# A change to a kernel

A Trainium2 kernel in raw Bass. Each change is traced through the code before it is run; then its result is given, and at the end why.

## The inputs

From the reference program:

~~~python
kernel_name = 'mk_audio_tower_d4_tok_audfeat256_r4_5cafc8'
~~~

The reference program's inputs, by name, type and shape:

~~~text
x: float32 [16, 1536, 64]
L0_tok_ln_g: float32 [64]
L0_tok_ln_b: float32 [64]
L0_tok_Wq: float32 [64, 64]
L0_tok_bq: float32 [64]
L0_tok_Wk: float32 [64, 64]
L0_tok_bk: float32 [64]
L0_tok_Wv: float32 [64, 64]
L0_tok_bv: float32 [64]
L0_tok_Wo: float32 [64, 64]
L0_tok_bo: float32 [64]
L0_attn_alpha: float32 [1]
L0_attn_dyt_w: float32 [64]
L0_attn_dyt_b: float32 [64]
L0_attn_w_in: float32 [128, 64]
L0_attn_b_in: float32 [128]
L0_attn_w_q: float32 [1, 128]
L0_attn_b_q: float32 [1]
L0_attn_w_k: float32 [1, 128]
L0_attn_b_k: float32 [1]
L0_attn_A: float32 [16, 16]
L0_attn_Bp: float32 [1, 1, 16]
L0_attn_Cp: float32 [128, 16]
L0_attn_conv_w: float32 [128, 1, 4]
L0_attn_w_out: float32 [64, 128]
L0_attn_b_out: float32 [64]
L0_ffn_sW1: float32 [64, 64]
L0_ffn_sb1: float32 [64]
L0_ffn_sW2: float32 [64, 128]
L0_ffn_sb2: float32 [128]
L0_ffn_sW3: float32 [128, 64]
L0_ffn_sb3: float32 [64]
L0_ffn_eW1: float32 [4, 64, 128]
L0_ffn_eb1: float32 [4, 128]
L0_ffn_eW2: float32 [4, 128, 64]
L0_ffn_eb2: float32 [4, 64]
L0_ffn_eW3: float32 [4, 64, 64]
L0_ffn_eb3: float32 [4, 64]
L0_ffn_gW: float32 [64, 4]
L0_ffn_gb: float32 [4]
L1_attn_w_qkv: float32 [192, 64]
L1_attn_w_proj: float32 [64, 64]
L1_attn_b_proj: float32 [64]
L1_attn_temperature: float32 [1]
L1_ffn_gamma: float32 [64]
L1_ffn_beta: float32 [64]
L1_ffn_Wr: float32 [64, 8]
L1_ffn_br: float32 [8]
L1_ffn_W1: float32 [8, 64, 128]
L1_ffn_b1: float32 [8, 128]
L1_ffn_W2: float32 [8, 128, 64]
L1_ffn_b2: float32 [8, 64]
L2_attn_Wq: float32 [64, 64]
L2_attn_Wk: float32 [64, 64]
L2_attn_Wv: float32 [64, 64]
L2_ffn_ln1_w: float32 [64]
L2_ffn_ln2_w: float32 [64]
L2_ffn_wq: float32 [64, 64]
L2_ffn_wk: float32 [32, 64]
L2_ffn_wv: float32 [32, 64]
L2_ffn_wo: float32 [64, 64]
L2_ffn_router_w: float32 [8, 64]
L2_ffn_w1: float32 [8, 170, 64]
L2_ffn_w2: float32 [8, 64, 170]
L2_ffn_w3: float32 [8, 170, 64]
L3_attn_Wq: float32 [64, 64]
L3_attn_bq: float32 [64]
L3_attn_Wk: float32 [64, 64]
L3_attn_bk: float32 [64]
L3_attn_Wv: float32 [64, 64]
L3_attn_bv: float32 [64]
L3_attn_scale: float32 [1]
L3_ffn_gate_w: float32 [64, 16]
L3_ffn_gate_b: float32 [16]
L3_ffn_w1: float32 [16, 64, 128]
L3_ffn_b1: float32 [16, 128]
L3_ffn_w2: float32 [16, 128, 64]
L3_ffn_b2: float32 [16, 64]
L3_ffn_gamma: float32 [64]
L3_ffn_beta: float32 [64]
~~~

## The kernel

This version passes the check below. Parts that the changes do not touch are left out, as marked.

~~~python
from contextlib import ExitStack
import concourse.bass as bass
from concourse import mybir
F32 = mybir.dt.float32
BF16 = mybir.dt.bfloat16
U32 = mybir.dt.uint32
ALU = mybir.AluOpType
ACT = mybir.ActivationFunctionType
AX = mybir.AxisListType
P = 128
CLIPS, ROWS, DIM = 16, 1536, 64
TOK = ROWS // 3
NT = TOK // P
LANES = 2
TURNS = CLIPS // LANES
HEADS, HD = 8, 8
EPS = 1e-5
# ... lines 18 to 61 left out
    at, out = 0, {}
# ... lines 63 to 67 left out
WHOLE_AT, WHOLE_N = offsets(WHOLE)
# ... lines 69 to 76 left out
    at, out = 0, []
# ... lines 78 to 83 left out
class Signal:
    def __init__(self, name, sem, known, noted):
        self.name, self.sem, self.known, self.noted, self.count = name, sem, known, noted, 0
    def inc(self, *event):
        self.count += 1
        self.noted[(self.name, event)] = self.count
        return self.sem, 1
    def at(self, *event):
        assert not self.known or (self.name, event) in self.known, (self.name, event)
        return self.sem, self.known.get((self.name, event), 1)
class Banks:
# ... lines 95 to 117 left out
    def filled(self, *key):
        slot, uses, _ = self.where(key)
        return self.filled_sems[slot], uses
# ... lines 121 to 123 left out
    def read(self, *key):
        slot, _, readers = self.where(key)
        return self.freed_sems[slot], max(readers, 1)
class Halves(Banks):
    def __init__(self, name, pairs, single, filled, freed, known, noted):
        self.pairs, self.single = pairs, single
        self.name, self.known, self.noted, self.order = name, known, noted, []
        self.filled_sems, self.freed_sems = filled, freed
        self.count = 2 * len(pairs) + 1
        self.place, self.last, self.at = {}, {}, 0
        uses, sums, at = [0] * self.count, [0] * self.count, 0
# ... lines 135 to 140 left out
    def next(self, at, width):
        while width == 2 and (at % self.count % 2 or at % self.count == self.count - 1):
            at += 1
        return at % self.count, at + width
# ... lines 145 to 149 left out
        bank, self.at = self.next(self.at, width)
# ... lines 151 to 168 left out
def finish(eng, instruction, sig, *event):
    if isinstance(sig, Banks):
        instruction.then_inc(*sig.free(*event))
        eng.wait_ge(*sig.read(*event))
    else:
        instruction.then_inc(*sig.inc(*event))
        eng.wait_ge(sig.sem, sig.count)
def audio_tower(nc, x, wsplit, wwhole, wbias, skew, out, known, noted):
    ctx = ExitStack()
    with ctx:
        def sb(name, shape, dt=F32):
            return ctx.enter_context(nc.sbuf_tensor(name, shape, dt))
        def semaphore(name):
            return ctx.enter_context(nc.semaphore(name))
        turn_sems = []
        def turn_semaphore(name):
            turn_sems.append(semaphore(name))
            return turn_sems[-1]
        def signal(name):
            return Signal(name, turn_semaphore(name), known, noted)
# ... lines 189 to 191 left out
        pair = Halves("pair", pair_t, turned_t, [turn_semaphore(f"half{i}_filled") for i in range(7)],
                      [turn_semaphore(f"half{i}_freed") for i in range(7)], known, noted)
# ... lines 194 to 209 left out
        identb = sb("identb", [P, P], BF16)
# ... lines 211 to 213 left out
        minus_half = sb("minus_half", [P, 12])
# ... lines 215 to 223 left out
        def W(name, rows=P, a=0, b=None):
            at, n = WHOLE_AT[name]
            if at >= KEPT:
                return lanes[0].arena[0:rows, at - KEPT:at - KEPT + n]
            return whole[0:rows, at + a:at + (n if b is None else b)]
# ... lines 229 to 233 left out
        class Lane:
            def __init__(self, n):
# ... lines 236 to 238 left out
                self.h, self.base, self.normed = [rows[:, 256 * k:256 * k + 256].rearrange("p (t d) -> p t d", t=NT)
                                                  for k in range(3)]
                self.small = rows[:, 768:1536].rearrange("p (a t e) -> p a t e", a=12, t=NT)
                self.stat = sb(f"stat_{n}", [P, 4, 12])
                self.xt0 = sb(f"xt0_{n}", [P, 3, 512], BF16)
                self.v64 = sb(f"v64_{n}", [P, NT, 65])
# ... lines 245 to 251 stand in the diff
                self.qs = part(0, 1024).rearrange("p (a c) -> p a c", a=2)
                self.ks = part(1024, 2048).rearrange("p (a c) -> p a c", a=4)
                self.v = part(4096, 2 * NT * 72).rearrange("p (s t h d) -> p s t h d", s=2, t=NT, h=8)
                self.hid = part(0, 4096).rearrange("p (a c) -> p a c", a=8)
# ... lines 256 to 265 stand in the diff
                self.xt = [self.xt0[:, :, :]] + [rows[:, 768 * k:768 * k + 768].bitcast(BF16).rearrange("p (a c) -> p a c", a=3)
                                                 for k in range(2)]
        prob_t = sb("prob_t", [P, 4096])
        lanes = [Lane(n) for n in range(LANES)]
        kern = prob_t[0:NST, 3072:3072 + SKEW]
# ... lines 271 to 274 left out
        y_t = lanes[0].arena[:, 4096:6144].rearrange("p (a c) -> p a c", a=2)
        mc_t = sb("mc_t", [P, 2, NT, P])
        q2_t = sb("q2_t", [P, 2, 512])
        prob = [prob_t[:, 1024 * k:1024 * k + 1024] for k in range(4)]
        o_t = sb("o_t", [P, 2, 512])
        recip16 = sb("recip16", [P, NT, 4])
# ... lines 281 to 286 stand in the diff
        staged = [semaphore("staged0"), semaphore("staged1")]
        placed = semaphore("placed")
        packed = [semaphore("packed0"), semaphore("packed1")]
        set_v = start_signal("set_v")
# ... lines 291 to 296 stand in the diff
        go = {e: semaphore(f"go_{e}") for e in ("pe", "act", "dve", "pool")}
        clip_loaded = [semaphore(f"clip_loaded{n}") for n in range(LANES)]
        def next_turn(eng, name):
# ... lines 300 to 306 stand in the diff
        var_ready = signal("var_ready")
        rstd_ready = signal("rstd_ready")
# ... lines 309 to 314 stand in the diff
        prob_used = signal("prob_used")
        att_ready = signal("att_ready")
        act_req = signal("act_req")
        act_rsp = signal("act_rsp")
        pe_req = signal("pe_req")
        gates_ready = signal("gates_ready")
        hid_a = signal("hid_a")
        hid_p = signal("hid_p")
        hid_used = signal("hid_used")
        acc_copied = signal("acc_copied")
        out_ready = signal("out_ready")
# ... lines 326 to 337 left out
        ATT = {
            "tok": [(n, src, g) for n in range(LANES) for src in range(2) for g in range(2)],
# ... lines 340 to 342 left out
        PIECES = {
            "tok": [("q", 0), ("k", 0), ("v", 1), ("k", 1), ("v", 2)],
# ... lines 345 to 347 left out
        LATER = {"tok": 2, "l1": 1, "causal": 0}
        def strip(h):
            return slice(32 * h, 32 * h + 32)
        ORDER = {
            "tok": ("e0 m1 t e3 m2 e1 m3 m0 e2 w", "m1 m3 e2 o m0 w e0 e3 m2 e1", "s m1 m0 e3 e2 e0 e1 m3 w m2", "e0 m1 e2 m3 m0 e1 w e3 m2"),
            "l1": ("e0 m1 t e3 m2 e1 m3 m0 e2 w", "m1 m3 e2 o m0 w e0 e3 m2 e1", "c s m1 m0 e3 e2 e0 e1 m3 w m2", "e0 m1 e2 m3 m0 e1 w e3 m2"),
            "causal": ("m0 e2 m1 e3 M0 M1 E2 E3 t w m2 e0 m3 e1 M2 M3 E0 E1", "m0 e2 m1 e3 M0 M1 E2 E3 w m2 e0 m3 e1 M2 M3 E0 E1 o",
# ... lines 355 to 360 stand in the diff
            return [int(entry[1]) for entry in order if entry[0] == name]
        def first(st, name, tile, h):
            return h == strips_in_turn(st, name, tile)[0]
        def last(st, name, tile):
            return strips_in_turn(st, name, tile)[-1]
        def run_schedule(st, do):
            units = len(ATT[st])
            for step in range(4 * units + 8):
                if step % max(LATER[st], 1) == 0 and step // max(LATER[st], 1) < len(PIECES[st]) and "h" in do:
                    if LATER[st]:
                        do["h"](lanes[1], PIECES[st][step // LATER[st]])
                for name, *strip_no in ORDER[st][step % 4]:
                    k = step - LATE[name]
                    if name in do and 0 <= k < 4 * units:
                        if name in "mMeEw":
                            do[name](k // 4, k % 4, *map(int, strip_no))
# ... lines 377 to 382 stand in the diff
                T = 1 << k
                n = min(T, TOPK - T)
                pe.wait_ge(*set_v.at("power", k))
                pe.matmul(pair_t[0][0:NST, 0:n], power_t[:, :], kern[:, 0:n], start=True, stop=True)
                pe.matmul(pair_t[1][0:NST, 0:NST], power_t[:, :], power[:, :], start=True, stop=True)
# ... lines 388 to 403 stand in the diff
            def project(st, L, what, src, w, tiles=2):
                ps = pair.take(pe, st, L.n, what)
                for j in range(tiles):
                    mm = mm3(pe, ps[:, j * 512:(j + 1) * 512], SW(*w[j]), L.xt[src])
                mm.then_inc(*pair.fill(st, L.n, what))
# ... lines 409 to 421 left out
            def piece(st, L, what):
                if what[0] == "own":
                    wait_xt(st, L.n, 0)
                    return own_scores(st, L)
                src = {"q": 0, "k": what[1] + 1, "v": what[1]}[what[0]] if st == "tok" else 0
                wait_xt(st, L.n, src)
                if what[0] == "v":
                    values(st, L, what[1], dict(tok="t_v", l1="l1_v", causal="c_v")[st], 32 if st == "causal" else 64)
                elif st == "causal":
                    project(st, L, what, 0, [("c_" + what[0],), ("c_" + what[0] + "s",)])
                else:
                    w = ("t_" if st == "tok" else "l1_") + what[0]
                    project(st, L, what, src, [(w, 128 * g, 128 * g + 128) for g in range(2)])
            def attention(st):
# ... lines 436 to 461 left out
                def turn_maxima(i):
                    if st == "l1":
                        pe.wait_ge(*maxima_ready.at(st, i))
                    else:
                        pe.wait_ge(*pair.read(st, i, "m", 3, last(st, "m", 3)))
# ... lines 467 to 486 left out
                def weigh(i, jt):
                    n, src, g = units[i]
                    L = lanes[n]
                    pe.wait_ge(*pair.read(st, i, "e", jt, last(st, "e", jt)))
# ... lines 491 to 501 left out
                    mm.then_inc(*prob_used.inc(st, i, jt))
# ... lines 503 to 511 left out
                run_schedule(st, dict(h=lambda L, what: piece(st, L, what), m=scores, M=scores_diagonal, t=turn_maxima, e=shifted,
                                      E=shifted_diagonal, w=weigh, s=turn_outputs))
# ... lines 514 to 613 left out
            def ffn0(L):
# ... lines 615 to 649 left out
                pe.matmul(heads_t[L.half, :], f0_w3[:, 1, :], L.att[:, 1, :], start=False, stop=True).then_inc(*hid_used.inc(st, n, 0))
                yield
                out_rows(st, L)
            def ffn_relu(st, L, g, E, w1, w2, sel):
# ... lines 654 to 670 left out
                for a in range(E // 2):
# ... lines 672 to 678 left out
                    pe.matmul(heads_t[L.half, :], W(w2, P, e * 64 + 64, e * 64 + 128), L.hid[:, e % 8 + 1, :], start=False,
                              stop=e + 2 == E).then_inc(*hid_used.inc(st, n, a))
# ... lines 681 to 755 left out
            def ffn2(L):
# ... lines 757 to 778 left out
                for a in range(-(-NC2 // 2)):
                    two = range(2 * a, min(2 * a + 2, NC2))
# ... lines 781 to 789 left out
                    mm.then_inc(*hid_used.inc(st, n, a))
# ... lines 791 to 799 left out
            with pe.Fori(0, TURNS) as turn:
                for st in STAGES:
                    if st not in ATT:
                        in_turn([dict(sparse=sparse, ffn0=ffn0, l2=l2_attn, ffn2=ffn2, l3=l3_attn, ffn1=ffn1, ffn3=ffn3)[st](L)
                                 for L in lanes])
                    else:
                        in_turn([turn_all(st, L) for L in lanes])
                        attention(st)
                        in_turn([out_heads(st, L, {"tok": "t_wo", "l1": "l1_wo", "causal": "c_wo"}[st]) for L in lanes])
                next_turn(pe, "pe")
        @block.scalar
        def _(act):
            def copy(o, i, scale=1.0):
                return act.activation(o, i, ACT.Copy, scale=scale)
            act.wait_ge(loaded, 160)
            act.activation(sig_c[:, :], W("a_Cp"), ACT.Sigmoid).then_inc(*set_a.inc("c"))
            act.activation(sig_b[:, :], W("a_BpT", NST), ACT.Sigmoid).then_inc(*set_a.inc("b"))
            act.wait_ge(*set_v.at("sel"))
            copy(sel0[:, :, :].rearrange("p a (j d) -> p (a j) d", j=2), sel8s[:, 0:4].unsqueeze(2).broadcast_to([P, 4, 64]))
            copy(sel1[:, :, :], sel8s[:, :].unsqueeze(2).broadcast_to([P, 8, P]))
            copy(sel2[:, :, :], sel8s[:, :].unsqueeze(2).broadcast_to([P, 8, HID]))
# ... lines 821 to 831 stand in the diff
                    copy(L.xt[src][:, 0:2, :].rearrange("p a b -> p (a b)"), ps[:, 0:1024]).then_inc(*pair.free(st, L.n, "turn", src))
            def attention(st):
                units = ATT[st]
                def exponentials(i, jt, h):
# ... lines 836 to 843 left out
                def shift(i):
                    if st == "l1":
                        n, _, g = units[i]
                        S, mine = lanes[n].small, slice(4 * g, 4 * g + 4)
                        act.wait_ge(*act_req.at(st, i))
                        act.activation(S[:, 4:6, :, mine], S[:, 2:4, :, mine], ACT.Exp).then_inc(*act_rsp.inc(st, i))
# ... lines 850 to 854 left out
                for L in lanes[0:1 if LATER[st] else 2]:
                    for what in PIECES[st]:
                        piece(st, L, what)
# ... lines 858 to 861 left out
            def piece(st, L, what):
                if what[0] in ("v", "own") or st == "causal":
                    return
                act.wait_ge(*pair.filled(st, L.n, what))
                ps = pair.view(st, L.n, what)
                for g in range(2):
                    a = 2 * what[1] + g
                    if what[0] == "k":
                        o, bias, scale = L.ks[:, a, :], t_bks[:, g:g + 1] if st == "tok" else kone3[:, 0:1], 1.0
                    else:
                        o, bias, scale = L.qs[:, a, :], t_bqs[:, g:g + 1] if st == "tok" else 0.0, 0.125 if st == "tok" else l1_qscale[:, 0:1]
                    i = act.activation(o, ps[:, g * 512:(g + 1) * 512], ACT.Identity, bias=bias, scale=scale)
                i.then_inc(*pair.free(st, L.n, what))
            def sparse(L):
                st, n = "sparse", L.n
                act.wait_ge(*act_req.at(st, n, "tanh"))
                act.activation(L.normed[:, 0:NT, :], L.base[:, :, :], ACT.Tanh, scale=W("a_alpha")).then_inc(*act_rsp.inc(st, n, "tanh"))
# ... lines 879 to 885 left out
                i.then_inc(*act_rsp.inc(st, n, "soft"))
# ... lines 887 to 891 left out
            def small_exp(st, L, tag, o, i):
                act.wait_ge(*act_req.at(st, L.n, tag))
                act.activation(o, i, ACT.Exp).then_inc(*act_rsp.inc(st, L.n, tag))
# ... lines 895 to 899 left out
            def acc_out(st, L, last):
                act.wait_ge(*hid_used.at(st, L.n, last))
                copy(L.att[L.half, 2, :], heads_t[L.half, :]).then_inc(*acc_copied.inc(st, L.n))
# ... lines 903 to 989 left out
            def ffn2(L):
                st, n = "ffn2", L.n
                def first(c):
                    rows = min(P, 8 * HID - P * c)
                    act.wait_ge(*pair.filled(st, n, "h", c))
                    act.activation(L.hid[0:rows, c % 8, :], pair.view(st, n, "h", c)[0:rows, 0:512], ACT.Silu).then_inc(*hid_a.inc(st, n, c))
# ... lines 996 to 1013 left out
            with act.Fori(0, TURNS) as turn:
                for st in STAGES:
                    if st not in ATT:
                        in_turn([dict(sparse=sparse, ffn0=ffn0, ffn1=ffn1, l2=l2, ffn2=ffn2, l3=l3, ffn3=ffn3)[st](L)
                                 for L in lanes])
                    else:
                        in_turn([features(st, L, 3 if st == "tok" else 1) for L in lanes])
                        attention(st)
# ... lines 1022 to 1035 stand in the diff
                    in_turn([stage(st, L) for L in lanes])
# ... lines 1037 to 1043 stand in the diff
                sp.dma_start(rope[32 * h:32 * h + 16, :, :].rearrange("p a c -> p (a c)"), wwhole[0:16, at:at + 1024]).then_inc(loaded, 16)
                sp.dma_start(rope[32 * h + 16:32 * h + 32, :, :].rearrange("p a c -> p (a c)"), wwhole[96:112, at:at + 1024]).then_inc(loaded, 16)
            split0, packed0 = SPLIT_AT["t_v"][0], CHIP_AT["t_v"][0]
            for c in range(-(-CHIP_N // CHUNK)):
                a, b = c * CHUNK, min((c + 1) * CHUNK, CHIP_N)
                if c < 2:
                    for name in ("t_q", "t_k", "l1_q", "l1_k") if c == 0 else ("c_q", "c_k", "c_qs", "c_ks"):
                        o, i = CHIP_AT[name][0] - a, SPLIT_AT[name][0]
                        if c == 0:
                            heads = wsplit[:, i:i + 512].rearrange("p (g m j c) -> p g j m c", g=2, m=2, j=2)[:, :, :, :, 0:32]
                            for g in range(2):
                                for j in range(2):
                                    sp.dma_start(f_t[:, 0, o + 128 * g + 64 * j:o + 128 * g + 64 * j + 64].rearrange("p (m c) -> p m c", m=2),
                                                 heads[:, g, j, :, :]).then_inc(packed[0], 16)
                        else:
                            sp.dma_start(f_t[:, 1, o:o + 128].rearrange("p (h c) -> p h c", h=4),
                                         wsplit[:, i:i + 512].rearrange("p (h c) -> p h c", h=4)[:, :, 0:32]).then_inc(packed[1], 16)
                    if c == 1:
                        sp.dma_start(f_t[:, 1, packed0 - a:b - a], wsplit[:, split0:split0 + b - packed0]).then_inc(packed[1], 16)
                else:
                    sp.wait_ge(*set_v.at("free", c))
                    sp.dma_start(f_t[:, c % 2, 0:b - a], wsplit[:, split0 + a - packed0:split0 + b - packed0]).then_inc(staged[c % 2], 16)
            at, be = WHOLE_AT["f0_w3"][0], WHOLE_AT["f0_be2"][0]
            for j in range(2):
                sp.dma_start(f0_w3[64 * j:64 * j + 64, 0:2, :],
                             wwhole[0:64, at:at + 256].rearrange("p (a j d) -> p j a d", a=2, j=2)[:, j, :, :]).then_inc(placed, 16)
                sp.dma_start(f0_be2x[64 * j:64 * j + 64, :], wwhole[0:64, be:be + 4]).then_inc(placed, 16)
            sp.dma_start(f0_w3[:, 2, :], wwhole[:, at + 256:at + 320]).then_inc(placed, 16)
            at = WHOLE_AT["f2_w2"][0]
            for c, k, row, r, m in PIECES2:
                sp.dma_start(f2_w2[row:row + m, c, :], wwhole[r:r + m, at + 64 * k:at + 64 * k + 64]).then_inc(placed, 16)
            sp.wait_ge(*set_v.at("cleared"))
            for st, name, experts, step in (("ffn0", "f0_b3", 5, 8), ("ffn1", "f1_b2", 8, 8), ("ffn3", "f3_b2", 16, 16)):
                at, c = BIAS_AT[name][0], BIAS_COLS[st]
                for k in range(3):
                    sp.dma_start(bias_t[step * k:step * k + experts, c:c + 64],
                                 wbias[0:1, at:at + 64 * experts].rearrange("o (e d) -> (o e) d", d=64)).then_inc(placed, 16)
            sp.wait_ge(*set_v.at("kernels"))
            sp.dma_start(skew.rearrange("n (s t) -> n s t", t=SKEW), kern[:, :].unsqueeze(1).broadcast_to([NST, P, SKEW]))\
                .then_inc(skew_done, 16)
# ... lines 1084 to 1093 stand in the diff
                    sp.wait_ge(*out_ready.at(L.n))
# ... lines 1095 to 1111 stand in the diff
            def step(i):
                finish(dve, i, v_step)
            def stride(i):
                i.then_inc(*v_step.inc())
                count = v_step.count
                yield
                dve.wait_ge(v_step.sem, count)
            def bcast(a, shape, axis=2):
                return a.unsqueeze(axis).broadcast_to(shape)
            QB, KB = WHOLE_AT["t_bq"][0] - KEPT, WHOLE_AT["t_bk"][0] + 4 - KEPT
            def start(i, *event):
                finish(dve, i, set_v, *(event or ("step", set_v.count)))
# ... lines 1124 to 1163 left out
            ):
                i.then_inc(*set_v.inc("const", set_v.count))
            for L in lanes:
                dve.memset(L.gp[:, :, :], 0.0).then_inc(*set_v.inc("const", set_v.count))
                dve.memset(L.v64[:, :, 64:65], 1.0).then_inc(*set_v.inc("const", set_v.count))
            dve.wait_ge(set_v.sem, set_v.count)
            start(dve.tensor_reduce(kone3[:, 0:3], W("ident").rearrange("p (h c) -> p c h", h=4)[:, MAX_ROW:MAX_ROW + 3, :], AX.X, ALU.add))
            for h in range(4):
                r, m = strip(h), h % 2
                start(dve.tensor_scalar(t_bqs[r, :], lanes[0].arena[r, QB + m:QB + 4:2], 0.125, None, ALU.mult))
                start(dve.tensor_scalar(t_bks[r, :], lanes[0].arena[r, KB + m:KB + 4:2], kone3[r, 0:1], None, ALU.add))
# ... lines 1175 to 1179 left out
                start(dve.tensor_copy(f0_be2[64 * j:64 * j + 64, :], f0_be2x[64 * j:64 * j + 64, j:4:2]))
            left = y_t[0:64, 0, 0:192]
            start(dve.tensor_copy(bias_p[:, 0, :], bias_t))
            start(dve.tensor_tensor(left, bias_t, bias_p[:, 0, :], ALU.subtract))
            start(dve.tensor_copy(bias_p[:, 1, :], left))
# ... lines 1185 to 1190 stand in the diff
                    step(dve.tensor_scalar(L.stat[:, 1, 0:T], L.stat[:, 0, 0:T], 1.0 / DIM, None, ALU.mult))
                    step(dve.tensor_tensor(L.cent[:, 0:T, :], src, bcast(L.stat[:, 1, 0:T], [P, T, 64]), ALU.subtract))
                    src = L.cent[:, 0:T, :]
                step(dve.tensor_tensor(L.sq[:, 0:T, :], src, src, ALU.mult))
                step(dve.tensor_reduce(L.stat[:, 0, 0:T], L.sq[:, 0:T, :], AX.X, ALU.add))
                dve.tensor_scalar(L.stat[:, 2, 0:T], L.stat[:, 0, 0:T], 1.0 / DIM, eps, ALU.mult, ALU.add)\
                    .then_inc(*var_ready.inc(st, L.n, tag))
                yield
                dve.wait_ge(*rstd_ready.at(st, L.n, tag))
                step(dve.tensor_tensor(dst, src, bcast(L.stat[:, 3, 0:T], [P, T, 64]), ALU.mult))
                if gamma is not None:
# ... lines 1202 to 1209 stand in the diff
                dve.tensor_tensor(L.parts[:, 0:T, 5, :], L.cent[:, 0:T, :], L.parts[:, 0:T, 2, :], ALU.subtract)\
                    .then_inc(*parts_ready.inc(st, L.n))
            def turned(st, L, src=0):
                dve.wait_ge(*pair.filled(st, L.n, "turn", src))
                ps = pair.view(st, L.n, "turn", src)[:].bitcast(BF16)
                dve.tensor_copy(L.xt[src][:, 2, :], ps[:, 1024:1536]).then_inc(*pair.free(st, L.n, "turn", src))
            def values8(st, L, src, s, bias):
# ... lines 1217 to 1221 left out
                finish(dve, ins, pair, st, L.n, "v", s)
                dve.nop().then_inc(*v_ready.inc(st, L.n, src))
            def own_scores(st, L):
# ... lines 1225 to 1227 left out
                step(dve.tensor_copy(prod[:, 0:256], ps[:, 0:256]))
                finish(dve, dve.tensor_tensor(prod[:, 0:256], ps[:, 512:768], prod[:, 0:256], ALU.mult), pair, st, L.n, "own")
                step(dve.tensor_reduce(S[:, 7, :, 0:8], prod[:, 0:256].rearrange("p (t h c) -> p t h c", t=NT, h=8), AX.X, ALU.add))
                step(dve.tensor_scalar(S[:, 1, :, 0:8], S[:, 7, :, 0:8], l1_qscale[:, 0:1], None, ALU.mult))
                step(dve.tensor_scalar(S[:, 0, :, 0:8], S[:, 1, :, 0:8], l1_diag[:, 0:1], None, ALU.add))
            def attention(st):
                units = ATT[st]
                def maxima(i, it, h):
# ... lines 1236 to 1240 left out
                    dve.tensor_reduce(neg, ps, AX.X, ALU.max, negate=True).then_inc(*pair.free(st, i, "m", it, h))
                    if st == "l1" and it == NT - 1 and h == last(st, "m", it):
                        n, _, g = units[i]
# ... lines 1244 to 1249 left out
                        dve.tensor_tensor(S[:, 2:4, :, mine], S[:, 0:2, :, mine], neg.unsqueeze(1).broadcast_to([P, 2, NT, 4]), ALU.add)\
                            .then_inc(*act_req.inc(st, i))
                def shift(i):
                    n, src, g = units[i]
                    dve.wait_ge(*pair.filled(st, i, "t"))
                    if i >= 2:
                        dve.wait_ge(*pair.filled(st, i - 2, "e", 3, last(st, "e", 3)))
                    finish(dve, dve.tensor_tensor(q2_t[:, i % 2, :], pair.view_one(st, i, "t"), lanes[n].qs[:, g, :], ALU.add),
                           pair, st, i, "t")
                def own_part(i):
                    if st != "l1":
                        return
                    n, _, g = units[i]
# ... lines 1263 to 1268 left out
                    step(dve.tensor_tensor(o, L.v[:, 0, :, 4 * g:4 * g + 4, :], S[:, 6, :, mine].unsqueeze(3).broadcast_to([P, NT, 4, 9]), ALU.mult))
                def normalise(i):
                    n, src, g = units[i]
                    L = lanes[n]
# ... lines 1273 to 1276 left out
                    if st == "l1":
                        o = L.own[:, g, :, :].rearrange("p t (h d) -> p t h d", h=4)
                        finish(dve, dve.tensor_tensor(o, ps[:, :, :, 0:9], o, ALU.add), pair, st, i, "s")
# ... lines 1280 to 1282 left out
                    if st == "l1":
                        step(dve.tensor_tensor(o, ps[:, :, :, 0:d], r.broadcast_to([P, NT, 4, d]), ALU.mult))
                    elif src == 0:
                        finish(dve, dve.tensor_tensor(o, ps[:, :, :, 0:d], r.broadcast_to([P, NT, 4, d]), ALU.mult), pair, st, i, "s")
                    else:
                        x8 = red[:, :, :].rearrange("p a (t h c) -> p (a t) h c", h=4, t=2)
                        finish(dve, dve.tensor_tensor(x8, ps[:, :, :, 0:d], r.broadcast_to([P, NT, 4, d]), ALU.mult), pair, st, i, "s")
                        step(dve.tensor_tensor(o, o, x8, ALU.add))
                    if i + 1 == len(units) or units[i + 1][0] != n:
                        dve.nop().then_inc(*att_ready.inc(st, n))
# ... lines 1293 to 1299 stand in the diff
                if bias is not None:
                    if not first:
                        step(dve.tensor_tensor(L.h[:, :, :], L.h[:, :, :], bcast(bias, [P, NT, 64], 1), ALU.add))
                        bias = None
                o = L.h[:, :, :] if dst is None else dst
                finish(dve, dve.tensor_tensor(o, ps, o if bias is None else bcast(bias, [P, NT, 64], 1), ALU.add), pair, st, L.n, "wo")
            def gating(st, L, E, bias=None, soft=False, renorm=False):
# ... lines 1307 to 1310 left out
                if E < 8:
                    yield from stride(dve.memset(S[:, 0, :, E:8], NEG))
                if bias is not None:
                    ins = dve.tensor_tensor(S[:, 0, :, 0:E], ps, bcast(bias, [P, NT, E], 1), ALU.add)
                else:
                    ins = dve.tensor_copy(S[:, 0, :, 0:E], ps)
                finish(dve, ins, pair, st, n, "gate")
                if soft:
                    yield from stride(dve.tensor_reduce(S[:, 1, :, 0:1], S[:, 0, :, 0:E], AX.X, ALU.max))
                    finish(dve, dve.tensor_tensor(S[:, 2, :, 0:E], S[:, 0, :, 0:E], S[:, 1, :, 0:1].broadcast_to([P, NT, E]), ALU.subtract),
# ... lines 1321 to 1323 left out
                    yield from stride(dve.tensor_reduce(S[:, 1, :, 1:2], S[:, 3, :, 0:E], AX.X, ALU.add))
# ... lines 1325 to 1338 left out
                else:
# ... lines 1340 to 1342 left out
                    yield from stride(dve.tensor_scalar(S[:, 6, :, 2:3], S[:, 6, :, 1:2], 1.0, None, ALU.add))
                    yield from stride(dve.reciprocal(S[:, 7, :, 0:1], S[:, 6, :, 2:3]))
                    yield from stride(dve.tensor_tensor(S[:, 7, :, 1:2], S[:, 7, :, 0:1], S[:, 6, :, 1:2], ALU.mult))
                number = bcast(W("iotae", P, 0, E), [P, NT, E], 1)
                for k in range(2):
                    yield from stride(dve.tensor_tensor(S[:, 8 + k, :, 0:E], number, S[:, 5, :, k:k + 1].broadcast_to([P, NT, E]), ALU.is_equal))
                    yield from stride(dve.tensor_tensor(S[:, 8 + k, :, 0:E], S[:, 8 + k, :, 0:E], S[:, 7, :, k:k + 1].broadcast_to([P, NT, E]), ALU.mult))
                yield from stride(dve.tensor_tensor(S[:, 8, :, 0:E], S[:, 8, :, 0:E], S[:, 9, :, 0:E], ALU.add))
                if st == "ffn0":
                    yield from stride(dve.memset(S[:, 8, :, 4:5], 1.0))
            def gate_parts(st, L, E):
                J, first, left = (2 if E == 16 else 4), L.small[:, 8, :, 0:E], L.small[:, 9, :, 0:E]
                part = [L.gp[:, :, :].rearrange("p t (j k e) -> p t j k e", j=J, k=4)[:, :, :, k, 0:E] for k in range(3)]
                def wide(a):
                    return a.unsqueeze(2).broadcast_to([P, NT, J, E])
                yield from stride(dve.tensor_copy(part[0], wide(first)))
                yield from stride(dve.tensor_tensor(left, first, part[0][:, :, 0, :], ALU.subtract))
                yield from stride(dve.tensor_copy(part[1], wide(left)))
                dve.tensor_tensor(part[2], wide(left), part[1], ALU.subtract).then_inc(*gates_ready.inc(st, L.n))
            def weighted(st, L, a, hidden):
                dve.wait_ge(*pair.filled(st, L.n, "g", a))
                rows, n = hidden.shape[0], hidden.shape[1]
                dve.tensor_tensor(hidden, hidden, pair.view(st, L.n, "g", a)[0:rows, 0:n], ALU.mult).then_inc(*pair.free(st, L.n, "g", a))
            def ones(L, sources):
# ... lines 1367 to 1377 stand in the diff
                ones(L, 2)
            def sparse(L):
                st, n, S = "sparse", L.n, L.small
                yield from layernorm(st, L, "ln", L.h[:, :, :], NT, L.base[:, :, :])
                finish(dve, dve.tensor_tensor(L.h[:, :, :], L.h[:, :, :], L.base[:, :, :], ALU.add), act_req, st, n, "tanh")
                yield
                dve.wait_ge(*act_rsp.at(st, n, "tanh"))
                xn = L.normed[:, 0:NT, :]
                yield from stride(dve.tensor_tensor(xn, xn, bcast(W("a_w"), [P, NT, 64], 1), ALU.mult))
                yield from stride(dve.tensor_tensor(xn, xn, bcast(W("a_b"), [P, NT, 64], 1), ALU.add))
                split_tokens(st, L)
# ... lines 1389 to 1395 left out
                finish(dve, dve.tensor_tensor(xp, ps, bcast(W("a_bin"), [P, NT, EXP], 1), ALU.add), pair, st, n, "xp")
                yield from stride(dve.tensor_tensor(xq, xp, xp, ALU.mult))
                yield from stride(dve.tensor_reduce(L.stat[:, 0, 0:NT], xq, AX.X, ALU.add))
                dve.tensor_scalar(L.stat[:, 2, 0:NT], L.stat[:, 0, 0:NT], 1e-24, None, ALU.max).then_inc(*var_ready.inc(st, n, "norm"))
                yield
                dve.wait_ge(*rstd_ready.at(st, n, "norm"))
                yield from stride(dve.tensor_tensor(xp, xp, bcast(L.stat[:, 3, 0:NT], [P, NT, EXP]), ALU.mult))
# ... lines 1403 to 1473 left out
                dve.nop().then_inc(*pe_req.inc(st, n, "xo"))
# ... lines 1475 to 1528 left out
            def l2(L):
# ... lines 1530 to 1537 left out
                for a in range(2):
                    dve.wait_ge(*pair.filled(st, n, "s", a))
                    ps = pair.view(st, n, "s", a)[:].rearrange("p (j c) -> p j c", j=2)
                    dve.tensor_reduce(S[:, 10, 2 * a:2 * a + 2, 0:1], ps, AX.X, ALU.max, negate=True).then_inc(*maxima_ready.inc(st, n, a))
# ... lines 1542 to 1570 left out
            def piece(st, L, what):
                if st == "causal" and what[0] == "v":
                    dve.wait_ge(*pair.filled(st, L.n, "v", 0))
                    ps = pair.view(st, L.n, "v", 0)[:, 0:NT * 32].rearrange("p (t h d) -> p t h d", t=NT, h=2)
                    step(dve.tensor_copy(L.v16[:, :, 0:4:2, 0:16], ps))
                    finish(dve, dve.tensor_copy(L.v16[:, :, 1:4:2, 0:16], ps), pair, st, L.n, "v", 0)
                    dve.nop().then_inc(*v_ready.inc(st, L.n, 0))
                elif what[0] == "v":
                    values8(st, L, max(what[1] - 1, 0), what[1], "t_bv" if st == "tok" else None)
                elif what[0] == "own":
                    own_scores(st, L)
                elif st == "causal":
                    rotate(L, what[0])
# ... lines 1584 to 1625 left out
            def l3(L):
# ... lines 1627 to 1635 left out
                dve.nop().then_inc(*v_ready.inc(st, n, 0))
# ... lines 1637 to 1642 left out
                dve.nop().then_inc(*maxima_ready.inc(st, n))
# ... lines 1644 to 1679 left out
def whole_array(w):
# ... lines 1681 to 1683 left out
        at, n = WHOLE_AT[name]
# ... lines 1685 to 1687 left out
        at, n = WHOLE_AT[name]
# ... lines 1689 to 1702 left out
    for k in range(6):
        for name, t in (("cos", cos), ("sin", sin)):
            at, _ = WHOLE_AT[name]
# ... lines 1706 to 1726 left out
        for src in range(2):
# ... lines 1728 to 1767 left out
        at, n = SPLIT_AT[name]
# ... lines 1769 to 1816 left out
    at = BIAS_AT["f0_b3"][0]
# ... lines 1818 to 1820 left out
        at, n = BIAS_AT[name]
# ... lines 1822 to 1830 left out
    for _ in range(2):
# ... lines 1832 to 1840 left out
~~~

## The check

Each version is built for the chip and then run in the instruction-level simulator with its race detector on. The run must end, and the outputs must be finite and agree with the reference within bounds. A version can fail by a data race, a semaphore race, a deadlock, NaN or inf, wrong values, a read of memory that it has not written, or a refusal by the build. The simulator fills memory that was never written with NaN and refuses most reads of bytes that still belong to an earlier tile. The race detector takes semaphore waits and drains, with what follows from them, as order. Queue order serves between TensorE's matmuls and transposes, except in the row-tile case below; on another engine it does not order a compute instruction's write after an earlier compute instruction's read, whatever the distance. It also counts as data races, when nothing orders them, two engines on one PSUM bank and 32-partition quadrant, reads included; two matmuls from different row tiles of one tiling mode into one bank and quadrant; and two Pool instructions in which different Q7 cores both read or both write the same 16 partitions, the cores being counted from each operand's start partition. A wait on an engine's compute instruction covers its earlier compute instructions. Most reads of SBUF or PSUM bytes last written under another tensor's name are refused, padding included.

## Change 1, to the kernel above

~~~diff
--- before.py
+++ after.py
@@ -245,7 +245,11 @@
                 self.heads_out = sb(f"heads_out_{n}", [P, NT, 64])
                 self.gp = sb(f"gp_{n}", [P, NT, P], BF16)
                 self.idx = sb(f"idx_{n}", [P, 4, 8], U32)
-                self.x = sb(f"x_{n}", [P, 12, 64])[:, :, :]
+                ahead = sb(f"ahead_{n}", [P, 2304])
+                self.ahead = ahead[:, :].bitcast(BF16).rearrange("p (s t c) -> p s t c", s=3, t=12)
+                self.ahead_sq = ahead[:, 0:768].rearrange("p (t d) -> p t d", t=12)
+                self.x = ahead[:, 768:1536].rearrange("p (t d) -> p t d", t=12)
+                self.ahead_stat = sb(f"ahead_stat_{n}", [P, 4, 12])
                 self.arena = sb(f"arena_{n}", [P, 6144])
                 def part(a, n, dt=F32):
                     return self.arena[:, a:a + n] if dt == F32 else self.arena[:, a:a + n].bitcast(dt)
@@ -256,10 +260,9 @@
                 self.att = part(4096, 2048).rearrange("p (a c) -> p a c", a=4)
                 self.gt = part(5632, 256, BF16)
                 self.half = slice(64 * n, 64 * n + 64)
-                self.parts = part(0, 2304, BF16).rearrange("p (t a d) -> p t a d", t=12, a=6)
-                self.normed12 = part(3072, 768).rearrange("p (t d) -> p t d", t=12)
-                self.sq = part(4864, 768).rearrange("p (t d) -> p t d", t=12)
-                self.cent = part(4096, 768).rearrange("p (t d) -> p t d", t=12)
+                self.parts = part(0, 768, BF16).rearrange("p (t a d) -> p t a d", t=NT, a=6)
+                self.sq = part(4864, 256).rearrange("p (t d) -> p t d", t=NT)
+                self.cent = part(4096, 256).rearrange("p (t d) -> p t d", t=NT)
                 self.v16 = part(4096, NT * 68).rearrange("p (t h d) -> p t h d", t=NT, h=4)
                 self.m3 = part(5120, NT * 65).rearrange("p (t d) -> p t d", t=NT)
                 self.perm = prob_t[:, 1024 * n:1024 * n + NT * 160].rearrange("p (t r) -> p t r", t=NT)
@@ -281,6 +284,7 @@
         prod = sb("prod", [P, 1024])
         red = sb("red", [P, 2, 64])
         bias_t = prod[0:64, 0:192]
+        ahead_left = prod[:, 192:960].rearrange("p (t d) -> p t d", t=12)
         def start_signal(name):
             return Signal(name, semaphore(name), known, noted)
         loaded = semaphore("loaded")
@@ -291,6 +295,10 @@
         set_a = start_signal("set_a")
         set_t = start_signal("set_t")
         skew_done = semaphore("skew_done")
+        first_loaded = semaphore("first_loaded")
+        first_ahead = start_signal("first_ahead")
+        first_var = start_signal("first_var")
+        first_rstd = start_signal("first_rstd")
         scan_loaded = semaphore("scan_loaded")
         stored = semaphore("stored")
         turn_done = semaphore("turn_done")
@@ -300,7 +308,6 @@
             eng.nop().then_inc(turn_done, 1)
             eng.wait_ge(go[name], 1)
             eng.sem_clear(go[name])
-        clip_read = signal("clip_read")
         v_step = signal("v_step")
         a_step = signal("a_step")
         p_step = signal("p_step")
@@ -309,6 +316,9 @@
         part1_ready = signal("part1_ready")
         part1_copied = signal("part1_copied")
         parts_ready = signal("parts_ready")
+        ahead_ready = signal("ahead_ready")
+        ahead_var = signal("ahead_var")
+        ahead_rstd = signal("ahead_rstd")
         roped = signal("roped")
         v_ready = signal("v_ready")
         maxima_ready = signal("maxima_ready")
@@ -355,6 +365,7 @@
                    "m0 e2 m1 e3 M0 M1 E2 E3 w m2 e0 m3 e1 M2 M3 E0 E1 s", "m0 e2 m1 e3 M0 M1 E2 E3 w m2 e0 m3 e1 M2 M3 E0 E1"),
         }
         ORDER = {st: [order.split() for order in orders] for st, orders in ORDER.items()}
+        AHEAD_FROM = 5
         LATE = dict(m=0, M=0, e=5, E=5, t=4, w=6, o=9, s=10, c=6)
         def strips_in_turn(st, name, tile):
             order = ORDER[st][(tile + LATE[name]) % 4]
@@ -377,6 +388,8 @@
                         else:
                             assert k % 4 == 0
                             do[name](k // 4)
+                if do.get("n") and AHEAD_FROM <= step:
+                    do["n"]()
         @block.tensor
         def _(pe):
             for k in range(8):
@@ -388,16 +401,19 @@
                 pe.matmul(pair_t[2][0:NST, 0:NST], power[:, :], power_t[:, :], start=True, stop=True).then_inc(*set_t.inc("power", k))
             pe.wait_ge(*set_v.at("all"))
             pe.wait_ge(scan_loaded, 16)
+            for L in lanes:
+                pe.wait_ge(*first_ahead.at(L.n))
             def turn_features(st, L, src):
                 n = L.n
-                pe.wait_ge(*part1_copied.at(st, n))
-                pe.wait_ge(*parts_ready.at(st, n))
+                if st != "tok":
+                    pe.wait_ge(*part1_copied.at(st, n))
+                    pe.wait_ge(*parts_ready.at(st, n))
                 ps = pair.take(pe, st, n, "turn", src)[:].bitcast(BF16)
                 for s in range(3):
                     for t in range(NT):
-                        mm = pe.transpose(ps[:, s * 512 + t * P:s * 512 + (t + 1) * P],
-                                          L.parts[:, src * NT + t, 2 * s:2 * s + 2, :].rearrange("p a d -> p (a d)"),
-                                          identb[:, :])
+                        two = L.ahead[:, s, src * NT + t, :] if st == "tok" else \
+                            L.parts[:, t, 2 * s:2 * s + 2, :].rearrange("p a d -> p (a d)")
+                        mm = pe.transpose(ps[:, s * 512 + t * P:s * 512 + (t + 1) * P], two, identb[:, :])
                 mm.then_inc(*pair.fill(st, n, "turn", src))
             def wait_xt(st, n, src):
                 pe.wait_ge(*pair.read(st, n, "turn", src))
@@ -821,11 +837,11 @@
             copy(sel3[:, :, :], sel16s[:, :].unsqueeze(2).broadcast_to([P, 16, P])).then_inc(*set_a.inc("sel"))
             act.wait_ge(*set_v.at("all"))
             def features(st, L, srcs=1):
-                act.wait_ge(*part1_ready.at(st, L.n))
-                T = srcs * NT
-                act.activation(L.parts[:, 0:T, 1:5:3, :], L.parts[:, 0:T, 0:1, :].broadcast_to([P, T, 2, 64]), ACT.Copy)\
-                    .then_inc(*part1_copied.inc(st, L.n))
-                yield
+                if st != "tok":
+                    act.wait_ge(*part1_ready.at(st, L.n))
+                    act.activation(L.parts[:, :, 1:5:3, :], L.parts[:, :, 0:1, :].broadcast_to([P, NT, 2, 64]), ACT.Copy)\
+                        .then_inc(*part1_copied.inc(st, L.n))
+                    yield
                 for src in range(srcs):
                     act.wait_ge(*pair.filled(st, L.n, "turn", src))
                     ps = pair.view(st, L.n, "turn", src)[:].bitcast(BF16)
@@ -1022,14 +1038,23 @@
                 next_turn(act, "act")
         @block.gpsimd
         def _(pool):
-            def rstd(st, L, tag, T):
+            def rstd(st, L, tag):
                 pool.wait_ge(*var_ready.at(st, L.n, tag))
-                pool.tensor_tensor(L.stat[:, 3, 0:T], L.stat[:, 2, 0:T], minus_half[:, 0:T], ALU.pow)\
+                pool.tensor_tensor(L.stat[:, 3, 0:NT], L.stat[:, 2, 0:NT], minus_half[:, 0:NT], ALU.pow)\
                     .then_inc(*rstd_ready.inc(st, L.n, tag))
+            def ahead_pow(L, var, rstd):
+                pool.wait_ge(*var.at(L.n))
+                pool.tensor_tensor(L.ahead_stat[:, 3, :], L.ahead_stat[:, 2, :], minus_half[:, :], ALU.pow).then_inc(*rstd.inc(L.n))
+            pool.wait_ge(*set_v.at("all"))
+            for L in lanes:
+                ahead_pow(L, first_var, first_rstd)
             def stage(st, L):
+                if st == "tok":
+                    ahead_pow(L, ahead_var, ahead_rstd)
+                    return
                 for tag in {"sparse": ["ln", "norm"], "causal": ["ln", "rms"], "ffn2": ["rms"], "ffn1": ["ln", "ln2"],
                             "ffn3": ["ln", "ln2"]}.get(st, ["ln"]):
-                    rstd(st, L, tag, 12 if st == "tok" else NT)
+                    rstd(st, L, tag)
                     yield
             with pool.Fori(0, TURNS) as turn:
                 for st in STAGES:
@@ -1037,7 +1062,10 @@
                 next_turn(pool, "pool")
         @block.sync
         def _(sp):
+            clip_in = x.rearrange("b (t p) d -> b p t d", p=P)
             sp.dma_start(whole[:, :], wwhole[:, 0:KEPT]).then_inc(loaded, 16)
+            for L in lanes:
+                sp.dma_start(L.x, clip_in[L.n]).then_inc(first_loaded, 16)
             sp.dma_start(lanes[0].arena[:, 0:LOADED - KEPT], wwhole[:, KEPT:LOADED]).then_inc(loaded, 16)
             at = WHOLE_AT["cos"][0]
             for h in range(4):
@@ -1084,10 +1112,10 @@
             sp.wait_ge(skew_done, 16)
             sp.dma_start(scan_t[:, :, :], skew[:, 0:P * (SKEW - 1)].rearrange("n (s t) -> s n t", t=SKEW - 1)[:, :, 0:TOPK])\
                 .then_inc(scan_loaded, 16)
-            clip_in = x.rearrange("b (t p) d -> b p t d", p=P)
             clip_out = out.rearrange("b (t p) d -> b p t d", p=P)
-            def load(turn):
+            def load_next(turn):
                 for L in lanes:
+                    sp.wait_ge(*pair.filled("tok", L.n, "turn", 2))
                     sp.dma_start(L.x, clip_in[turn * LANES + L.n]).then_inc(clip_loaded[L.n], 16)
             def store(turn):
                 for L in lanes:
@@ -1095,17 +1123,16 @@
                     sp.dma_start(clip_out[turn * LANES + L.n], L.h[:, :, :]).then_inc(stored, 16)
                 sp.wait_ge(stored, 16 * LANES)
                 sp.wait_ge(turn_done, 4)
-                for s in turn_sems + [stored, turn_done]:
+                for s in turn_sems + clip_loaded + [stored, turn_done]:
                     sp.sem_clear(s)
                 for e in go.values():
                     sp.sem_inc(e, 1)
-            load(0)
+            for L in lanes:
+                sp.wait_ge(*first_ahead.at(L.n))
             with sp.Fori(0, TURNS - 1) as turn:
-                for L in lanes:
-                    sp.wait_ge(*clip_read.at(L.n))
-                    sp.sem_clear(clip_loaded[L.n])
-                load(turn + 1)
+                load_next(turn + 1)
                 store(turn)
+            load_next(0)
             store(TURNS - 1)
         @block.vector
         def _(dve):
@@ -1185,6 +1212,36 @@
             start(dve.tensor_tensor(bias_p[:, 2, :], left, bias_p[:, 1, :], ALU.subtract))
             dve.wait_ge(*set_a.at("sel"))
             start(dve.memset(minus_half[:, :], -0.5), "all")
+            def next_clip(L, step, var, rstd, last):
+                x, sq, stat = L.x, L.ahead_sq, L.ahead_stat
+                def wide(k):
+                    return bcast(stat[:, k, :], [P, 12, 64])
+                yield from step(dve.tensor_reduce(stat[:, 0, :], x, AX.X, ALU.add))
+                yield from step(dve.tensor_scalar(stat[:, 1, :], stat[:, 0, :], 1.0 / DIM, None, ALU.mult))
+                yield from step(dve.tensor_tensor(x, x, wide(1), ALU.subtract))
+                yield from step(dve.tensor_tensor(sq, x, x, ALU.mult))
+                yield from step(dve.tensor_reduce(stat[:, 0, :], sq, AX.X, ALU.add))
+                dve.tensor_scalar(stat[:, 2, :], stat[:, 0, :], 1.0 / DIM, EPS, ALU.mult, ALU.add).then_inc(*var.inc(L.n))
+                yield
+                dve.wait_ge(*rstd.at(L.n))
+                yield from step(dve.tensor_tensor(x, x, wide(3), ALU.mult))
+                yield from step(dve.tensor_tensor(x, x, bcast(W("t_g"), [P, 12, 64], 1), ALU.mult))
+                yield from step(dve.tensor_tensor(x, x, bcast(W("t_b"), [P, 12, 64], 1), ALU.add))
+                pairs = [L.ahead[:, s, :, :].rearrange("p t (a d) -> p t a d", a=2) for s in range(3)]
+                yield from step(dve.tensor_copy(pairs[0], bcast(x, [P, 12, 2, 64])))
+                yield from step(dve.tensor_copy(pairs[2][:, :, 0, :], x))
+                yield from step(dve.tensor_tensor(ahead_left, x, pairs[0][:, :, 0, :], ALU.subtract))
+                yield from step(dve.tensor_copy(pairs[1], bcast(ahead_left, [P, 12, 2, 64])))
+                finish(dve, dve.tensor_tensor(pairs[2][:, :, 1, :], ahead_left, pairs[1][:, :, 0, :], ALU.subtract), last, L.n)
+            def first_stride(i):
+                event = ("step", set_v.count)
+                i.then_inc(*set_v.inc(*event))
+                yield
+                dve.wait_ge(*set_v.at(*event))
+            dve.wait_ge(first_loaded, 32)
+            for L in lanes:
+                for _ in next_clip(L, first_stride, first_var, first_rstd, first_ahead):
+                    pass
             def layernorm(st, L, tag, src, T, dst, gamma=None, beta=None, eps=EPS, centre=True):
                 if centre:
                     step(dve.tensor_reduce(L.stat[:, 0, 0:T], src, AX.X, ALU.add))
@@ -1202,8 +1259,8 @@
                     step(dve.tensor_tensor(dst, dst, bcast(gamma, [P, T, 64], 1), ALU.mult))
                 if beta is not None:
                     step(dve.tensor_tensor(dst, dst, bcast(beta, [P, T, 64], 1), ALU.add))
-            def split_tokens(st, L, T=NT):
-                x32 = L.normed12 if T == 12 else L.normed[:, :, :]
+            def split_tokens(st, L):
+                T, x32 = NT, L.normed[:, :, :]
                 finish(dve, dve.tensor_copy(L.parts[:, 0:T, 0, :], x32), part1_ready, st, L.n)
                 step(dve.tensor_tensor(L.cent[:, 0:T, :], x32, L.parts[:, 0:T, 0, :], ALU.subtract))
                 step(dve.tensor_copy(L.parts[:, 0:T, 2:4, :], bcast(L.cent[:, 0:T, :], [P, T, 2, 64])))
@@ -1293,7 +1350,15 @@
                 for L in lanes[0:1 if LATER[st] else 2]:
                     for what in PIECES[st]:
                         piece(st, L, what)
-                run_schedule(st, dict(h=lambda L, what: piece(st, L, what), m=maxima, t=shift, c=own_part, s=normalise))
+                def clips():
+                    for L in lanes:
+                        dve.wait_ge(clip_loaded[L.n], 16)
+                        yield from next_clip(L, stride, ahead_var, ahead_rstd, ahead_ready)
+                ahead = clips() if st == "tok" else None
+                run_schedule(st, dict(h=lambda L, what: piece(st, L, what), m=maxima, t=shift, c=own_part, s=normalise,
+                                      n=(lambda: next(ahead, None)) if ahead else None))
+                for _ in ahead or ():
+                    pass
             def rows_add(st, L, first, bias=None, dst=None):
                 dve.wait_ge(*pair.filled(st, L.n, "wo"))
                 ps = pair.view(st, L.n, "wo")[:, 0:NT * 64].rearrange("p (t d) -> p t d", t=NT)
@@ -1367,11 +1432,6 @@
                 step(dve.memset(L.v[:, 0:sources, :, :, 8:9], 1.0))
             def tok(L):
                 n = L.n
-                dve.wait_ge(clip_loaded[n], 16)
-                yield from layernorm("tok", L, "ln", L.x, 12, L.normed12, W("t_g"), W("t_b"))
-                dve.nop().then_inc(*clip_read.inc(n))
-                split_tokens("tok", L, 12)
-                yield
                 for src in range(3):
                     turned("tok", L, src)
                 yield
~~~

### Trace

**1. Hunks in order.**
- Lane: `x` (768 fp32) becomes `ahead` (2304 fp32) with the views `ahead`, `ahead_sq`, `x`. `ahead_stat` [P,4,12] is new.
- Lane arena: `parts` shrinks to 768 fp32, `sq` and `cent` to 256. `normed12` goes.
- `ahead_left` = `prod[:,192:960]`.
- Semaphores: `first_loaded`, `first_ahead`, `first_var`, `first_rstd`, `ahead_ready`, `ahead_var`, `ahead_rstd` are added. `clip_read` goes.
- Schedule: `AHEAD_FROM` and hook `n`.
- PE: waits for `first_ahead`. Tok transposes read `L.ahead` with no parts waits.
- ACT: tok features skip the copy.
- Pool: `ahead_pow`, twice at start and once per lane in tok.
- SP: first loads early, `load_next` after `pair.filled(...,"turn",2)`, `clip_loaded` cleared in `store`, and a last `load_next(0)`.
- DVE: `next_clip`, run at setup and inside tok attention. `tok` loses its layernorm.

**2. Shapes and aliasing in `ahead`.** 2304 fp32 is 4608 bf16 = 3·12·128. Plane s=0 takes fp32 columns 0:768, which is `ahead_sq`. Plane s=1 takes 768:1536, which is `x`. Plane s=2 takes 1536:2304. Does a plane overwrite data still needed? `pairs[0]` is written after `tensor_reduce(stat[:, 0, :], sq, ...)` was waited for. `pairs[2][:, :, 0, :]` and `ahead_left` both read `x`, each through a step with a wait, before `pairs[1]` covers `x`. The last instruction needs only `ahead_left` and `pairs[1]`. All views belong to one tensor, so no foreign name is read.

**3. Values.** The old six parts were hi at 0, 1 and 4, mid at 2 and 3, and low at 5. Read in twos these are (hi,hi), (mid,mid), (hi,low). The new planes are `pairs[0]`=(hi,hi), `pairs[1]`=(mid,mid), `pairs[2]`=(hi, left−mid). They match, and PE reads `L.ahead[:, s, src * NT + t, :]`, 128 contiguous bf16. The layernorm keeps its sequence: sum, 1/64, subtract, square, sum, scale plus EPS, power −0.5, gamma, beta.

**4. Operands.** `bcast(x, [P, 12, 2, 64])` has three free dims, as the output has. The operands start at partition 0 in SBUF. The Pool power is [P,12] in SBUF with the full `minus_half`, written before `"all"`, for which Pool now waits. `W("t_g")` and `W("t_b")` were read every turn before, and the code that uses them still reads the same place.

**5. Startup.** Two DMAs add 16 each to `first_loaded`, and DVE waits for 32, so both have landed in full. Lane 0: `first_var` reaches 1, Pool writes `ahead_stat[:,3]`, `first_rstd` reaches 1, DVE goes on, `first_ahead` is 1. Lane 1 gives 2 in each. `first_stride` names each event by `set_v.count`, which grows, so no key repeats. PE and SP wait for 1 and then 2. ACT does not wait for `first_ahead`; can it disturb the work? Its first tok action is `pair.filled(... "turn" ...)`, which follows PE's wait. DVE's setup then writes only `ahead`, `ahead_stat` and `prod`.

**6. Reload against PE's reads.** PE transposes src 0, 1, 2 of a lane, and the last `mm` of src 2 increments the fill. TensorE matmuls complete in program order per the Trainium skill's tensor engine page, so SP's wait covers all 36 reads. The DMA then writes s=1. DVE writes s=0 (`sq`) only after `dve.wait_ge(clip_loaded[L.n], 16)`, hence also after PE's reads. The old `x` accesses by DVE are behind `finish(... last, L.n)`.

**7. Next turn's reads.** PE no longer waits for parts. What orders DVE's writes of turn k before PE's transposes of turn k+1? DVE's `finish` waits on `ahead_ready` at 1 and 2, later adds to `turn_done`, SP waits for 4 and increments `go`, and PE waits on `go["pe"]`. That chain orders it. In turn 0 `first_ahead` does so.

**8. `clip_loaded`.** One DMA per lane and turn gives 16. DVE waits for each lane's 16 before its `turn_done`, and SP clears after `turn_done` 4. SP's next load is behind the clear in SP's own program. Turn 0 loads clips 2 and 3, turn 3 loads 8 and 9, turn 6 loads 14 and 15, and turn 7 loads clips 0 and 1 again. Without that last load DVE's wait would hang; `load_next(0)` supplies it. SP's waits on the pair semaphores come before SP's own clear.

**9. Hook count.** Tok has 8 units, so 40 steps, and steps 5 to 39 give 35 calls. One clip yields 5+1+7=13 times, so 26 for two, and the final call ends lane 1's tail. `next(ahead, None)` tolerates exhaustion. In `stride` the count is captured before the yield, so later `v_step` increments only raise a semaphore whose own earlier step was counted. DVE completes in order, so the value is not met early.

**10. Deadlock.** DVE stalls for `clip_loaded` need only SP, which needs tok turn 2, already done before attention. DVE stalls for `ahead_rstd` need Pool, whose tok stage is `ahead_pow` for lane 0 and then 1, the order DVE signals. Pool's `stage` returns with no yield, yet remains a generator. ACT's tok features likewise keep a `yield` in their body. ACT and DVE free the turn banks lane by lane as before: three turns of lane 0, then lane 1.

**11. `ahead_left` in `prod`.** It lives across yields. Does tok code write `prod` meanwhile? `own_scores` uses `prod[:,0:256]`, but only for "own", absent from tok's `PIECES`. `normalise` uses `red` in tok. The body of `values8` and part of `normalise` are left out. `bias_t` ends at column 192. Lane 1 rewrites `ahead_left` only after lane 0's `finish`. The final drain loop ends the work before l1.

**12. Removed waits.** With `part1_copied` and `parts_ready` gone from tok, what orders ACT's writes of `qs`, `ks` and `xt[1:]` after earlier use? In turn 0 that is `set_v.at("all")`, in later ones `go`, with `stored` waited for before `go` for `L.h`. The arena no longer holds tok parts, so its old conflict with `qs` vanishes. `parts` at 4·6·64 bf16 = 768 fp32 fits its remaining users.

**13. Stat hazards.** DVE rewrites `stat[:,0]` a turn later, after the read was followed by `ahead_var`, Pool and `ahead_rstd`. Pool rewrites `stat[:,3]` after DVE's read was stepped.

**14. Space.** Each lane grows by 6144+192 bytes, 12,672 in all. `KEPT` and the split weights are left out, so the total cannot be formed. Six more semaphores are added net; their total is not printed in full.

**15. Weighing.** No printed line shows a fault. The riskiest new access is PE's unguarded read of `L.ahead` across turns, closed by `finish(..., last, L.n)` with `turn_done` and `go`. What remains open is SBUF space and the unseen users of `prod`. The forecast is a pass.

Verdict before the run: it passes the check (chance of passing: 85 in 100).

### Result

The version passed the check. It also gave the right result on a Trainium2 chip.

## Why change 1 passed

A near version failed with a data race:

~~~text
RaceCondition: Single-core race (core 0)
WRITE(ahead_0) without proper synchronization with prior op READ(ahead_0) which is PE instruction #29, but this WRITE is only synchronized with PE instructions through #24. The current op is SDMA packets on HWDGE queue of SP (qSPDynamicHW) engines 0,1,2,3,4,5,6,7,8,9,10,11,12,13,14,15 (#82 on engine 0).
Prior Instruction I-97 :  PE Matmult out=[dt.bfloat16@pair0_set+512:[[2048, 128], [1, 128]]] in=[dt.bfloat16@identb_set:[[128, 128], [1, 128]], dt.bfloat16@ahead_0_set+1536:[[4608, 128], [1, 128]]] start_tensor_calc=True stop_tensor_calc=True is_transpose=True tile_size=(128, 128) tile_position=(0, 0) 
[cut]
~~~

From that version to this one:

~~~diff
--- before.py
+++ after.py
@@ -1116,4 +1116,5 @@
             def load_next(turn):
                 for L in lanes:
+                    sp.wait_ge(*pair.filled("tok", L.n, "turn", 2))
                     sp.dma_start(L.x, clip_in[turn * LANES + L.n]).then_inc(clip_loaded[L.n], 16)
             def store(turn):
@@ -1352,5 +1353,4 @@
                 def clips():
                     for L in lanes:
-                        dve.wait_ge(*pair.filled(st, L.n, "turn", 2))
                         dve.wait_ge(clip_loaded[L.n], 16)
                         yield from next_clip(L, stride, ahead_var, ahead_rstd, ahead_ready)
~~~

The easiest place to break is the clip reload. `L.x` is now `ahead[:, 768:1536]`, the bytes of plane s=1 that PE transposes. `load_next` therefore has to come after those reads. `sp.wait_ge(*pair.filled("tok", L.n, "turn", 2))` stands directly before the `sp.dma_start(L.x, ...)`, and that fill is attached to the last of the lane's 36 transposes. TensorE matmuls complete in program order (a skill page fact), so the wait covers all of them.

The near version had this wait on DVE, before `dve.wait_ge(clip_loaded[L.n], 16)`. There it delayed DVE's own writes but not SP's DMA. The message names a WRITE of `ahead_0` by SP's queue against a READ by PE #29 at `ahead_0_set+1536`. Bf16 element 1536 is fp32 column 768, the first of `L.x`. The output offset 512 gives s=1, t=0. The setup loop prints 3 matmuls for each of 8 trips, 24 in all, and four s=0 transposes follow, so #29 is likely the first s=1 transpose. SP was ordered only through #24, likely by way of `first_ahead`. DVE's s=0 writes stay safe without their own wait, because `clip_loaded` is raised only by a DMA issued after PE's fill.

The trace in hindsight. The forecast was right. Step 6 decided it: the SP wait covers 36 reads (3 sources, 3 planes, 4 tiles), and DVE is covered through `clip_loaded`. The counts hold on recount: 13 yields per clip, 35 hook calls, 12,672 bytes, six net semaphores. Step 15 names the cross-turn read of `L.ahead` as riskiest, while the near version failed at the reload that step 6 had already closed. Steps 11 and 14 rested on left-out lines: the body of `values8`, part of `normalise`, `KEPT`, and the full semaphore list. The result settles these doubts: the kernel builds within SBUF and its semaphores, and no unseen user of `prod` disturbs `ahead_left` in the checked run.

To carry over. When a DMA's destination comes to share bytes with data that another engine reads, check that the queue issuing the DMA itself waits for the last of those reads. A wait on the engine that later consumes the loaded data does not hold the DMA back.
